# A change to a kernel

A Trainium2 kernel in raw Bass. Each change is traced through the code before it is run; then its result is given, and at the end why.

## The inputs

From the reference program:

~~~python
kernel_name = 'mk_prb_d2_jaxref_r8_3534d8'
~~~

The reference program's inputs, by name, type and shape:

~~~text
L0_attn_inputs: float32 [8, 1024, 128]
L0_attn_key_param_tokens: float32 [512, 128]
L0_attn_value_param_tokens: float32 [512, 128]
L0_ffn_norm_scale: float32 [128]
L0_ffn_wg: float32 [128, 16]
L0_ffn_bg: float32 [16]
L0_ffn_w1: float32 [16, 128, 256]
L0_ffn_b1: float32 [16, 256]
L0_ffn_w2: float32 [16, 128, 128]
L0_ffn_b2: float32 [16, 128]
L1_attn_Wq: float32 [128, 128]
L1_attn_Wk: float32 [128, 128]
L1_attn_Wv: float32 [128, 128]
L1_attn_Wb: float32 [128, 4]
L1_attn_conv_q_w: float32 [128, 1, 4]
L1_attn_conv_k_w: float32 [128, 1, 4]
L1_attn_conv_v_w: float32 [128, 1, 4]
L1_attn_rms_w: float32 [32]
L1_attn_Wo: float32 [128, 128]
L1_ffn_w_gate: float32 [352, 128]
L1_ffn_w_up: float32 [352, 128]
L1_ffn_w_down: float32 [128, 352]
~~~

## The kernel

This version passes the check below. Parts that the changes do not touch are left out, as marked.

~~~python
import math
from contextlib import ExitStack
import numpy as np
import concourse.bass as bass
from concourse import mybir
F32 = mybir.dt.float32
F32R = mybir.dt.float32r
BF16 = mybir.dt.bfloat16
I32 = mybir.dt.int32
ALU = mybir.AluOpType
ACT = mybir.ActivationFunctionType
AX = mybir.AxisListType.X
P = 128
BATCH, SEQ, DIM = 8, 1024, 128
TOKENS = BATCH * SEQ
TILE = 512
SUBS = TILE // P
TILES = TOKENS // TILE
# ... lines 19 to 21 left out
EXPERTS, TOPK = 16, 4
# ... lines 23 to 25 left out
HEADS, HD = 4, 32
TAPS = 4
CH = 32
# ... lines 29 to 31 left out
GROUP = 128
GROUPS = SEQ // GROUP
NCH = BATCH * GROUP // CH
CG = GROUP // CH
CHUNKS = SEQ // CH
# ... lines 37 to 41 left out
class Chain:
    def __init__(self, eng, sem, base):
        self.eng, self.sem, self.base, self.n = eng, sem, base, 0
# ... lines 45 to 48 left out
def wait_free(eng, sem, t, per_tile, depth=2):
    if isinstance(t, int) and t < depth:
        return
    eng.wait_ge(sem, (t - (depth - 1)) * per_tile)
# ... lines 53 to 58 left out
def wait_before_product(pe, passed, sem, value):
    pe.wait_ge(sem, value)
    pe.sem_inc(passed, 1)
def sweep(eng, tiles, stages, straight_steps=0):
    most = max(lag for lag, _ in stages)
    first = max(most + 2 + (most % 2), straight_steps)
    def straight(s):
        for lag, stage in stages:
            if 0 <= s - lag < tiles:
                stage(s - lag, (s - lag) % 2)
    for s in range(first):
        straight(s)
    with eng.Fori(first // 2, tiles // 2) as i:
        for u in range(2):
            for lag, stage in stages:
                stage(2 * i + (u - lag), (u - lag) % 2)
    for s in range(tiles, tiles + most):
        straight(s)
# ... lines 77 to 109 left out
def chunks_of(ap, t, u):
    return ap[bass.ds(t // 2 * CG, CG), :, HB * u:HB * u + HB, :].rearrange("c p b t -> p c (b t)")
def by_chunk(ap):
    return ap.rearrange("p (c n) -> p c n", c=CG)
# ... lines 114 to 121 left out
def two_blocks_kernel(nc, x, key, value, norm_scale, wg, bg, w1, b1, w2, b2,
                      Wq, Wk, Wv, Wb, conv_q, conv_k, conv_v, rms_w, Wo, w_gate, w_up, w_down, out):
    with ExitStack() as ctx:
        def keep(name, shape, dt=F32):
            return ctx.enter_context(nc.sbuf_tensor(name, shape, dt))
        def scratch(name, shape, dt=F32):
            return nc.dram_tensor(name, shape, dt, kind="Internal").ap()
        w = dict(
            setup_sems=[],
            late=ctx.enter_context(nc.semaphore("late_loads")),
# ... lines 132 to 144 left out
            upper=keep("upper", [P, 2, CH]),
# ... lines 146 to 155 left out
        kept = dict(
            kq=scratch("kq_scratch", [CHUNKS, P, 2, BATCH, CH]),
# ... lines 158 to 162 left out
            gate=scratch("gate_scratch", [EXPERTS, TOKENS]),
        )
        early = ctx.enter_context(ExitStack())
        def first(name, shape, dt=F32):
            return early.enter_context(nc.sbuf_tensor(name, shape, dt))
# ... lines 168 to 178 left out
        with ExitStack() as front:
            f = dict(
                xmT=front.enter_context(nc.sbuf_tensor("xmT", [P, TOKENS], F32)),
                gate=kept["gate"],
            )
            with ExitStack() as raw:
                def until_experts(name, shape, dt=F32):
                    return raw.enter_context(nc.sbuf_tensor(name, shape, dt))
# ... lines 187 to 196 left out
                    top=until_experts("top", [P, NSUB, 8]),
                )
                turn_pass(nc, w, f, x, value, w1, w2, b2, Wq, Wk, Wv, Wb, conv_q, conv_k, conv_v)
                tokens_pass(nc, w, f)
# ... lines 201 to 208 stand in the diff
        def sb(name, shape, dt=F32):
            return ctx.enter_context(nc.sbuf_tensor(name, shape, dt))
        def sem(name):
            w["setup_sems"].append(ctx.enter_context(nc.semaphore(name)))
            return w["setup_sems"][-1]
# ... lines 214 to 218 left out
        ps = [ctx.enter_context(nc.psum_tensor(f"setup_ps{i}", [P, 512], F32)) for i in range(3)]
        loaded = sem("setup_loaded")
        gpsimd_done, filled = sem("setup_gpsimd"), sem("setup_filled")
        chain_sem, turned, taken = sem("setup_chain"), sem("setup_turned"), sem("setup_taken")
# ... lines 223 to 231 left out
        def _(block):
# ... lines 233 to 257 left out
            def _(pool):
# ... lines 259 to 265 left out
                for h in range(HEADS):
                    rows = slice(HD * h, HD * h + HD)
# ... lines 268 to 311 left out
            def _(pe):
# ... lines 313 to 315 left out
                for c in range(PC):
                    mm = pe.transpose(ps[0][:, P * c:P * c + P], key_rows[:, c, :], ident[:, :])
                mm.then_inc(turned, 1)
                for c in range(PC):
                    mm = pe.matmul(ps[1][:, 0:DIM], key_rows[:, c, :], key_rows[:, c, :], start=(c == 0),
# ... lines 321 to 323 left out
                for s in range(2):
                    mm = pe.transpose(ps[2][:, EXPERTS * s:EXPERTS * s + EXPERTS], b1_split[:, s, :],
# ... lines 326 to 360 left out
def turn_pass(nc, w, f, x, value, w1, w2, b2, Wq, Wk, Wv, Wb, conv_q, conv_k, conv_v):
    with ExitStack() as ctx:
        def sb(name, shape, dt=F32):
            return ctx.enter_context(nc.sbuf_tensor(name, shape, dt))
        def sem(name):
            w["setup_sems"].append(ctx.enter_context(nc.semaphore(name)))
            return w["setup_sems"][-1]
# ... lines 368 to 382 left out
        tr = [ctx.enter_context(nc.psum_tensor(f"turn_m{i}", [P, TILE], F32)) for i in range(2)]
        zl = ctx.enter_context(nc.psum_tensor("turn_z", [P, 2, 512], F32))
        trs = ctx.enter_context(nc.psum_tensor("turn_s", [P, TILE], F32))
        gel = sb("first_gel", [P, PC, TILE])
        ps_w = [ctx.enter_context(nc.psum_tensor(f"first_w{i}", [P, TILE], F32)) for i in range(2)]
        ps_o = ctx.enter_context(nc.psum_tensor("first_o", [P, SUBS, DIM], F32))
# ... lines 389 to 398 left out
        def _(block):
# ... lines 400 to 555 left out
            def _(pe):
                def turn_m(t, u):
# ... lines 558 to 560 left out
                    for j in range(SUBS):
                        mm = pe.transpose(tr[u][:, P * j:P * j + P], xm[u][:, j, :], w["ident"][:, :])
                    mm.then_inc(m_turned, 1)
                def project_z(t, u):
# ... lines 565 to 567 left out
                    for j in range(SUBS):
                        mm = pe.matmul(zl[:, j // 2, (j % 2) * n:(j % 2) * n + n], mT[u][:, P * j:P * j + P],
                                       w["gram_wg"][:, :], start=True, stop=True)
                    mm.then_inc(z_ready, 1)
                def turn_s(t, u):
                    pe.wait_ge(xs_ready, t + 1)
                    wait_free(pe, s_kept, t, 1, depth=1)
                    for j in range(SUBS):
                        mm = pe.transpose(trs[:, P * j:P * j + P], xs[u][:, j, :], w["ident"][:, :])
# ... lines 577 to 587 left out
                def mix(t):
# ... lines 589 to 592 left out
                    for j in range(SUBS):
                        for c in range(PC):
                            mm = pe.matmul(ps_o[:, j, :], gel[:, c, P * j:P * j + P], w["value"][:, c, :],
# ... lines 596 to 602 left out
def tokens_pass(nc, w, f):
    with ExitStack() as ctx:
        def sb(name, shape, dt=F32):
            return ctx.enter_context(nc.sbuf_tensor(name, shape, dt))
        def sem(name):
            return ctx.enter_context(nc.semaphore(name))
# ... lines 609 to 614 left out
        ps_o = [ctx.enter_context(nc.psum_tensor(f"tok_o{i}", [P, SUBS, DIM], F32)) for i in range(2)]
        ps_g = ctx.enter_context(nc.psum_tensor("tok_g", [EXPERTS, TILE], F32))
        ps_f = ctx.enter_context(nc.psum_tensor("tok_f", [P, TILE], F32))
# ... lines 618 to 638 left out
        def _(block):
# ... lines 640 to 735 left out
            def _(pe):
# ... lines 737 to 743 left out
                def turn_weights(s):
# ... lines 745 to 750 left out
                    for c, (at, n) in enumerate(FCH):
                        if i < 2:
                            mm = pe.transpose(ps_f[:, at:at + n], gu_q[0:n, 3 * i + c, :], w["ident"][0:n, 0:n])
                        else:
                            mm = pe.transpose(ps_f[0:n, P * c:P * c + P], down_q[:, at:at + n], w["ident"][:, :])
                    mm.then_inc(w_turned, 1)
                def turn_gates(tile):
# ... lines 758 to 761 left out
                    for j in range(SUBS):
                        mm = pe.transpose(ps_g[:, P * j:P * j + P], cum2[:, SUBS * tile + j, :], w["ident"][:, :])
                    mm.then_inc(g_turned, 1)
                def mix(n):
# ... lines 766 to 768 left out
                    for j in range(SUBS):
                        for c in range(PC):
                            mm = pe.matmul(ps_o[n % 2][:, j, :], gel[n % 2][:, c, P * j:P * j + P], w["value"][:, c, :],
# ... lines 772 to 787 left out
                    sp.dma_start(f["gate"][:, TILE * tile:TILE * tile + TILE], gateT[tile % 2][:, :])\
# ... lines 789 to 792 left out
def experts_pass(nc, w, f):
    with ExitStack() as ctx:
        def sb(name, shape, dt=F32):
            return ctx.enter_context(nc.sbuf_tensor(name, shape, dt))
        def sem(name):
            return ctx.enter_context(nc.semaphore(name))
# ... lines 799 to 813 left out
        ps_y = [ctx.enter_context(nc.psum_tensor(f"moe_y{i}", [P, SUBS, DIM], F32)) for i in range(2)]
# ... lines 815 to 859 left out
        def _(block):
# ... lines 861 to 877 left out
            def _(pe):
                def up(t, parity, e):
# ... lines 880 to 917 left out
                def turn_y(t, parity):
                    pe.wait_ge(y_copied, t + 1)
                    for j in range(SUBS):
                        mm = pe.transpose(ps_y[parity][:, j, :], yT[:, P * j:P * j + P], w["ident"][:, :])
# ... lines 922 to 999 left out
            def _(dve):
# ... lines 1001 to 1051 left out
                def step(t, parity, e, more):
# ... lines 1053 to 1072 left out
                    if isinstance(t, int) and t == TILES - 1 and e == 12:
                        dve.wait_ge(counted, SUBS * t)
                        second_stats(dve, Chain(dve, stats_chain, 0), w, slice(0, SUBS * t)).then_inc(stats_ready, 1)
# ... lines 1076 to 1083 left out
                    count(TILES - 1)
                    dve.wait_ge(counted, NSUB)
                    dve.wait_ge(weights_lo, 4)
                split_tile(0, 0)
# ... lines 1088 to 1094 stand in the diff
        def sem(name):
            return ctx.enter_context(nc.semaphore(name))
        HIST = TAPS - 1
        NT = TILE // CH
# ... lines 1099 to 1116 left out
        v_cols, v_rows = sb("v_cols", [P, TILE]), [sb(f"v_rows{i}", [P, TILE]) for i in range(2)]
        v_weighed = sem("v_weighed")
        ps_n = ctx.enter_context(nc.psum_tensor("prj_n", [P, TILE], F32))
        ps_q = ctx.enter_context(nc.psum_tensor("prj_q", [P, TILE], F32))
# ... lines 1121 to 1126 stand in the diff
        xq_scaled, q_sized, q_over_ready = sem("xq_scaled"), sem("q_sized"), sem("q_over_ready")
        xn_ready, xq_ready, n_turned, q_turned = sem("xn_ready"), sem("xq_ready"), sem("n_turned"), sem("q_turned")
        nT_ready, qT_ready, q_stored = sem("nT_ready"), sem("qT_ready"), [sem(f"q_stored{i}") for i in range(2)]
        convolved, squashed, beta_ready = sem("convolved"), sem("squashed"), sem("beta_ready")
        squared, to_square, inverted = sem("squared"), sem("to_square"), sem("n_inverted")
        out_ready, stored = sem("prj_out_ready"), [sem(f"prj_stored{i}") for i in range(2)]
        query_stored = [sem(f"query_stored{i}") for i in range(2)]
# ... lines 1134 to 1136 left out
        last_columns = slice(SUBS * (TILES - 1), NSUB)
# ... lines 1138 to 1140 left out
        def _(block):
# ... lines 1142 to 1155 left out
            def _(dve):
# ... lines 1157 to 1219 left out
                def divide_k(t, u):
                    dve.wait_ge(inverted, t + 1)
                    r = k_rows[u][:, :].rearrange("p (n d) -> p n d", d=HD)
                    dve.tensor_tensor(r, r, inv[:, :].unsqueeze(2).to_broadcast([P, NT, HD]), ALU.mult)\
# ... lines 1224 to 1233 left out
                    dve.wait_ge(nT_ready, t + 1)
                    wait_free(dve, convolved, t, 4)
                    dve.tensor_tensor(nT_lo[u][:, :, HIST:], by_batch(ps_n), nT_hi[u][:, :, HIST:], ALU.subtract)\
                       .then_inc(nT_lo_ready, 1)
# ... lines 1238 to 1243 stand in the diff
                    act.activation(part[:, :, 0:HIST], w["ident"][:, 0:HB * HIST].rearrange("p (b t) -> p b t", b=HB),
                                   ACT.Copy, scale=0.0).then_inc(no_past, 1)
                def normalise(t, u):
                    if isinstance(t, int) and t == 2:
# ... lines 1248 to 1254 left out
                def square(t, u):
                    for k, rows in enumerate((k_rows[u], q_rows)):
                        act.wait_ge(to_square, 2 * t + k + 1)
                        act.activation(sq[k][:, :], rows[:, :], ACT.Square).then_inc(squared, 1)
# ... lines 1259 to 1272 left out
                def squash(which):
                    def stage(t, u):
# ... lines 1275 to 1278 left out
                        for k in which:
                            act.wait_ge(convolved, 4 * t + k + 1)
                            to = (chunks_by_batch(q_out[u][:, :]), silu_k[u][:, :], silu_v[u][:, :], tanh_b[u][:, :])[k]
                            bank = tokens_by_batch(ps_k[k][:, :]) if k == 0 else ps_k[k][:, :]
                            act.activation(to, bank, ACT.Silu if k < 3 else ACT.Tanh,
                                           scale=1.0 if k < 3 else 0.5).then_inc(squashed, 1)
                    return stage
                def betas(t, u):
                    act.wait_ge(squashed, 4 * t + 4)
                    act.activation(beta[u][:, :], tanh_b[u][:, :], ACT.Identity, scale=0.5, bias=half[:, 0:1])\
                       .then_inc(beta_ready, 1)
                def keep_past(t, u):
                    if not (isinstance(t, int) and t < 2):
                        act.wait_ge(convolved, 4 * (t - 1))
                        act.wait_ge(nT_lo_ready, t - 1)
                        for part in (nT_hi[u], nT_lo[u]):
                            act.activation(part[:, :, 0:HIST], part[:, :, GROUP:], ACT.Copy).then_inc(past, 1)
                def keep_q(t, u):
                    act.wait_ge(q_turned, t + 1)
                    wait_sent(act, q_stored, t, u, 16)
                    act.activation(qT[u][:, :], ps_q[:, :], ACT.Copy).then_inc(qT_ready, 1)
# ... lines 1300 to 1307 stand in the diff
                    pe.wait_ge(xn_ready, (t + 1) * SUBS)
                    if not (isinstance(t, int) and t == 0):
                        pe.wait_ge(nT_lo_ready, t)
                    for j in range(SUBS):
                        mm = pe.transpose(ps_n[:, P * j:P * j + P], xn[u][:, j, :], w["ident"][:, :])
                    mm.then_inc(n_turned, 1)
                def turn_q(t, u):
# ... lines 1315 to 1317 left out
                    for j in range(SUBS):
                        mm = pe.transpose(ps_q[:, P * j:P * j + P], xq[u][:, j, :], w["ident"][:, :])
                    mm.then_inc(q_turned, 1)
                def product(bank, hi, lo, u, j, start, stop):
                    shifted = slice(j, j + GROUP)
# ... lines 1323 to 1325 left out
                def convolve(t, u, which):
# ... lines 1327 to 1331 left out
                    for k in which:
                        if not (isinstance(t, int) and t == 0):
                            pe.wait_ge(squashed, 4 * (t - 1) + k + 1)
                        for j in range(TAPS):
                            mm = product(ps_k[k], conv_hi[:, k, j, :], conv_lo[:, k, j, :], u, j, j == 0,
                                         j == TAPS - 1)
                        mm.then_inc(convolved, 1)
                def betas(t, u):
                    if not (isinstance(t, int) and t == 0):
                        pe.wait_ge(squashed, 4 * t)
                    flat = "p h d -> p (h d)"
                    product(ps_k[3], wb_hi[:, :, :].rearrange(flat), wb_lo[:, :, :].rearrange(flat), u, HIST, True,
# ... lines 1344 to 1353 stand in the diff
                    sp.wait_ge(qT_ready, t + 1)
                    sp.dma_start(kept["xq"][:, bass.ds(TILE * t, TILE)], qT[u][:, :]).then_inc(q_stored[u], 16)
                def store(t, u):
                    sp.wait_ge(out_ready, 2 * t + 2)
                    sp.dma_start(chunks_of(kept["v"], t, u), by_chunk(v_rows[u][:, :])).then_inc(stored[u], 16)
                    sp.dma_start(chunks_of(kept["k"], t, u), by_chunk(k_out[u][:, :])).then_inc(stored[u], 16)
                    sp.dma_start(chunks_of(kept["kr"], t, u), by_chunk(k_rows[u][:, :])).then_inc(stored[u], 16)
                    sp.dma_start(chunks_of(kept["kq"][:, :, 0, :, :], t, u), by_chunk(kb_out[u][:, :]))\
                      .then_inc(stored[u], 16)
                def store_query(t, u):
                    sp.wait_ge(squashed, 4 * t + 1)
                    sp.dma_start(chunks_of(kept["kq"][:, :, 1, :, :], t, u), by_chunk(q_out[u][:, :]))\
                      .then_inc(query_stored[u], 16)
                def load_begun(t, u):
                    if isinstance(t, int) and t == TILES - 1:
                        for i in range(BEGUN):
# ... lines 1370 to 1381 stand in the diff
        def sem(name):
            return ctx.enter_context(nc.semaphore(name))
        def ps(name, shape):
            return ctx.enter_context(nc.psum_tensor(name, shape, F32))
        B = BATCH
        AHEAD = 3 * CG
        kg_in = [sb(f"kg_in{i}", [P, B, CH]) for i in range(2)]
        kqg_in = [sb(f"kqg_in{i}", [P, 2, B, CH]) for i in range(2)]
# ... lines 1390 to 1399 stand in the diff
        tc = [sb(f"tc{i}", [P, B, CH]) for i in range(2)]
        o_buf = [sb(f"o_buf{i}", [P, B, CH]) for i in range(2)]
# ... lines 1402 to 1414 stand in the diff
        st_ready, o_copied = sem("st_ready"), sem("o_copied")
        HALF = 15
        SOLVE = 2 * (CH - 1)
        COLUMNS_AT = (5, 4, 4, 3)
        WARM = 2
# ... lines 1420 to 1425 stand in the diff
        def _(block):
# ... lines 1427 to 1433 stand in the diff
                def load_kq(k):
                    if k >= 2:
                        sp.wait_ge(read_q, WARM + k - 1)
                    sp.dma_start(kq_in[k % 2][:, :, :, :], kept["kq"][k, :, :, :, :]).then_inc(kq_loaded[k % 2], 16)
                def load_v(k):
                    if k >= 2:
                        sp.wait_ge(r_ready, WARM + k - 1)
                    sp.dma_start(v_in[k % 2][:, :, :], kept["v"][k, :, :, :]).then_inc(v_loaded[k % 2], 16)
                def load_rows(k):
                    if k >= 2:
# ... lines 1444 to 1464 stand in the diff
                        load_gram(k + AHEAD + 2)
                    if k + 2 < CHUNKS:
                        load_v(k + 2)
                        load_kq(k + 2)
                        load_rows(k + 2)
                    if k + AHEAD + 3 == CHUNKS:
                        for u in range(2):
                            sp.wait_ge(g_loaded[u], 32 * CHUNKS // 2)
                            sp.sem_inc(g_loaded[u], 32 * AHEAD // 2)
                for u in range(2):
                    sp.wait_ge(o_stored[u], 16 * CHUNKS // 2)
            @block.gpsimd
            def _(pool):
                pool.memset(nothing[:, :], 0.0).then_inc(zeroed, 1)
                fill = Chain(pool, eye_filled, 0)
                fill.step(pool.memset(eye[:, :, :], 0.0))
                fill.step(pool.affine_select(out=eye[:, :, :], in_=eye[:, :, :], compare_op=ALU.not_equal, fill=1.0,
                                             base=0, pattern=[[1, CH], [-1, CH]], channel_multiplier=0))
# ... lines 1483 to 1488 left out
                pool.sem_inc(gram_taken, TAKEN_SEED)
                pool.wait_ge(gram_taken, TAKEN_SEED + CHUNKS)
                pool.sem_inc(gram_taken, AHEAD)
            @block.tensor
            def _(pe):
                def gram(i, p, ahead):
                    wait_before_product(pe, passed, g_loaded[p], 32 * (i + ahead // 2 + 1))
                    wait_before_product(pe, passed, gram_taken, 2 * i + (p + ahead + 1))
                    for b in range(B):
                        for rows in heads():
                            mm = pe.matmul(ps_g[p][rows, b, :, :], kg_in[p][rows, b, :], kqg_in[p][rows, :, b, :],
                                           start=True, stop=True)
                    mm.then_inc(grammed, 1)
                def products(out, stationary, moving, start):
                    for b in range(B):
                        for rows in heads():
                            mm = pe.matmul(out[rows, b, :], stationary[rows, b, :], moving[rows, b, :],
                                           start=start and b == 0, stop=b == B - 1, skip_group_check=True)
                    return mm
                def chunk(i, p):
                    after = 2 * i + (p + 1)
                    wait_before_product(pe, passed, st_ready, after)
                    wait_before_product(pe, passed, kq_loaded[p], 16 * (i + 1))
                    products(ps_r, kq_in[p][:, 0, :, :], ST, True).then_inc(read_k, 1)
                    gram(i, p, FIRST)
                    wait_before_product(pe, passed, tc_ready, after)
                    wait_before_product(pe, passed, r_ready, after)
                    products(ps_m, tc[p], r, True).then_inc(mid_done, 1)
                    wait_before_product(pe, passed, o_copied, after)
                    products(ps_o, kq_in[p][:, 1, :, :], ST, True).then_inc(read_q, 1)
                    wait_before_product(pe, passed, kr_loaded[p], 16 * (i + 1))
                    wait_before_product(pe, passed, mid_ready, after)
                    products(ps_st, kr_in[p], mid, False).then_inc(st_done, 1)
                    wait_before_product(pe, passed, attn_loaded[p], 16 * (i + 1))
                    products(ps_o, attn[p], mid, False).then_inc(out_done, 1)
# ... lines 1524 to 1530 stand in the diff
                    for p in range(2):
                        chunk(i, p)
            @block.scalar
            def _(act):
                def set_eye(g):
                    if g >= 3:
                        act.wait_ge(t_ready, g - 2)
                    act.activation(tinv[g % 3][:, :, :], eye[:, :, :], ACT.Copy).then_inc(eyed, 1)
                def copy_gram(q):
                    g, c = q // CG, q % CG
                    if c == 0 and g >= 1:
                        act.wait_ge(l_turned, g)
                    act.wait_ge(grammed, q + 1)
                    act.activation(lt[:, :, B * c:B * c + B].rearrange("p j n -> p n j"), ps_g[q % 2][:, :, 0, :],
                                   ACT.Copy).then_inc(lt_copied, 1)
                def copy_t(k):
                    g, c = k // CG, k % CG
# ... lines 1548 to 1550 left out
                    act.activation(tc[k % 2][:, :, :], tt[g % 2][:, B * c:B * c + B, :], ACT.Copy).then_inc(tc_ready, 1)
                def step(k):
                    if k + AHEAD < CHUNKS:
                        copy_gram(k + AHEAD)
                    act.wait_ge(mid_done, WARM + k + 1)
                    act.wait_ge(out_done, WARM + k)
                    act.activation(mid[:, :, :], ps_m[:, 0:B, :], ACT.Copy).then_inc(mid_ready, 1)
                    act.wait_ge(read_q, WARM + k + 1)
                    act.wait_ge(st_done, WARM + k + 1)
                    act.activation(ST[:, :, :], ps_st[:, 0:B, :], ACT.Copy).then_inc(st_ready, 1)
                    if (k + 1) % CG:
                        copy_t(k + 1)
                    if k >= 2:
                        act.wait_ge(o_stored[k % 2], 16 * (k // 2))
                    act.wait_ge(out_done, WARM + k + 1)
                    act.activation(o_buf[k % 2][:, :, :], ps_o[:, 0:B, :], ACT.Copy).then_inc(o_copied, 1)
                    if (k + 1) % CG == 0 and k + 1 < CHUNKS:
                        copy_t(k + 1)
                    act.wait_ge(o_copied, SEEDED + k + 1)
                    act.dma_start(kept["o"][k, :, :, :], o_buf[k % 2][:, :, :]).then_inc(o_stored[k % 2], 16)
                    if k in (CHUNKS - 5, CHUNKS - 4):
# ... lines 1572 to 1579 stand in the diff
                    copy_gram(q)
                copy_t(0)
                for k in range(CHUNKS):
                    if k % CG == 0 and k // CG + 3 < GROUPS:
                        set_eye(k // CG + 3)
                    step(k)
                for h in range(2):
                    ffn.size_h(act, 1, 1, h)
            @block.vector
            def _(dve):
                def take_gram(q):
# ... lines 1591 to 1603 stand in the diff
                    m, n = j + 1, CH - 1 - j
                    if j > 0:
                        dve.wait_ge(solve[g % 2], SOLVE * (g // 2) + 2 * j)
                    dve.tensor_tensor(prod[g % 2][:, m:, 0:m], lower[g % 3][:, m:, j:m].to_broadcast([P, n, m]),
                                      tinv[g % 3][:, j:m, 0:m].to_broadcast([P, n, m]), ALU.mult)\
                       .then_inc(solve[g % 2], 1)
                def subtract(g, j):
                    m = j + 1
                    dve.wait_ge(solve[g % 2], SOLVE * (g // 2) + 2 * j + 1)
                    dve.tensor_tensor(tinv[g % 3][:, m:, 0:m], tinv[g % 3][:, m:, 0:m], prod[g % 2][:, m:, 0:m],
                                      ALU.subtract).then_inc(solve[g % 2], 1)
# ... lines 1615 to 1619 left out
                def turn_t(g):
                    dve.wait_ge(solve[g % 2], SOLVE * (g // 2 + 1))
# ... lines 1622 to 1665 left out
                def scan(g):
                    late, soon, ahead = g + 1, g + 2, g + 3
                    second = iter(range(HALF, CH - 1))
                    first = iter(range(HALF))
                    for c in range(CG):
                        residue(CG * g + c)
                        for i in range(COLUMNS_AT[c] if late < GROUPS else 0):
                            if soon < GROUPS and (c, i) != (CG - 1, COLUMNS_AT[c] - 1):
                                eliminate((late, next(second)), (soon, next(first)))
                            else:
                                eliminate((late, next(second)))
                            if i == 1 and ahead < GROUPS:
                                take_gram(CG * ahead + c)
                        ffn_beside(CG * g + c)
                    if ahead < GROUPS:
# ... lines 1681 to 1689 stand in the diff
                    take_gram(CG + c)
                eliminate((0, CG))
                turn_gram(1)
                start = CG + 1
                for j in range(HALF):
                    eliminate((0, start + j), (1, j))
                    if j in (1, 2):
                        take_gram(2 * CG + j - 1)
                for j in range(start + HALF, CH - 1):
                    eliminate((0, j))
                    if j - start - HALF < CG - WARM:
                        take_gram(2 * CG + WARM + j - start - HALF)
# ... lines 1702 to 1705 left out
BEGUN = 2
class Ffn:
    NB = FFN // FP4
    def __init__(self, nc, ctx, w):
        def sb(name, shape, dt=F32):
            return ctx.enter_context(nc.sbuf_tensor(name, shape, dt))
        def sem(name):
            return ctx.enter_context(nc.semaphore(name))
        self.w = w
        self.x_in = [sb(f"x_in{i}", [P, TILE]) for i in range(2)]
        self.gated = [sb(f"gated{i}", [P, SUBS, FFN]) for i in range(2)]
        self.lifted = [sb(f"lifted{i}", [P, SUBS, FFN]) for i in range(2)]
        self.hid = [sb(f"hid_f{i}", [P, SUBS, FFN]) for i in range(2)]
        self.size, self.over = sb("h_size", [P, SUBS, FFN]), sb("h_over", [P, SUBS, FFN])
        self.minus_c = sb("minus_c", [P, 1])
        self.h_scale, self.h_inv = sb("h_scale", [P, SUBS * self.NB]), sb("h_inv", [P, SUBS * self.NB])
        self.x_loaded = [sem(f"x_in_loaded{i}") for i in range(2)]
        self.up, self.silued, self.joined = sem("ffn_up"), sem("silued"), sem("joined")
        self.gate_up, self.up_copied = sem("ffn_gate_up"), sem("up_copied")
        self.h_scaled, self.h_sized, self.h_over, self.c_set = (
            sem("h_scaled"), sem("h_sized"), sem("h_over_ready"), sem("c_set"))
        self.h_chain, self.h_ready, self.round_chain = sem("h_chain"), sem("h_ready"), sem("h_round_chain")
# ... lines 1728 to 1736 left out
    def up_proj(self, pe, t, u, subtiles, banks):
        wait_landed(pe, self.x_loaded, t, u, 16)
        for j in subtiles:
            for a, read, done in ((0, self.silued, self.gate_up), (1, self.up_copied, self.up)):
                if not (isinstance(t, int) and t == 0 and j < 2):
                    pe.wait_ge(read, SUBS * t + j - 1)
                pe.matmul(banks[a][j % 2][:, 0:FFN], self.x_in[u][:, P * j:P * j + P], self.w["wgu"][:, a, :],
                          start=True, stop=True).then_inc(done, 1)
    def silu(self, act, t, u, subtiles, banks):
        wait_free(act, self.joined, t, 1)
        for j in subtiles:
            act.wait_ge(self.gate_up, SUBS * t + j + 1)
            act.activation(self.gated[u][:, j, :], banks[0][j % 2][:, 0:FFN], ACT.Silu).then_inc(self.silued, 1)
            act.wait_ge(self.up, SUBS * t + j + 1)
            act.activation(self.lifted[u][:, j, :], banks[1][j % 2][:, 0:FFN], ACT.Copy).then_inc(self.up_copied, 1)
# ... lines 1752 to 1792 left out
        dve.scalar_tensor_tensor(x, self.half(self.over, h), FP4_SHIFT * FP4_ONE, x, ALU.add, ALU.subtract)\
           .then_inc(self.round_chain, 1)
    def multiply_h(self, dve, t, u, h):
        dve.wait_ge(self.round_chain, 4 * t + 3 + h)
# ... lines 1797 to 1802 stand in the diff
            stage(t, u, *parts)
    return run
def finish_pass(nc, w, kept, ffn, out):
    with ExitStack() as ctx:
        def sb(name, shape, dt=F32):
            return ctx.enter_context(nc.sbuf_tensor(name, shape, dt))
        def sem(name):
            return ctx.enter_context(nc.semaphore(name))
        def ps(name, shape):
            return ctx.enter_context(nc.psum_tensor(name, shape, F32))
        NT = TILE // CH
        o_in = [sb(f"o_in{i}", [P, TILE]) for i in range(2)]
        rows, sq = sb("o_rows", [P, TILE]), sb("o_sq", [P, TILE])
# ... lines 1816 to 1820 left out
        ps_u = [[ps(f"fin_{a}{i}", [P, 512]) for i in range(2)] for a in "gu"]
        ps_h = [ps(f"fin_h{c}", [P, TILE]) for c in range(3)]
        ps_f = ps("fin_f", [P, SUBS, DIM])
        o_loaded = [sem(f"o_loaded{i}") for i in range(2)]
        divided, squared, inverted = sem("o_divided"), sem("o_squared"), sem("o_inverted")
        o_chain, o_ready = sem("o_chain"), sem("o_ready")
        h_turned, h_copied = sem("h_turned"), sem("h_copied")
        down, final, stored = sem("ffn_down"), sem("final"), [sem(f"fin_stored{i}") for i in range(2)]
        acc = w["acc"]
        @nc_block(nc)
        def _(block):
            @block.gpsimd
            def _(pool):
                def invert_o(t, u):
                    pool.wait_ge(o_chain, 2 * t + 2)
                    pool.tensor_tensor(inv[:, :], m2[:, :], w["minus_half"][:, 0:1].to_broadcast([P, NT]), ALU.pow).then_inc(inverted, 1)
                sweep(pool, TILES, [(1, invert_o)])
            @block.sync
# ... lines 1839 to 1849 stand in the diff
                                 .rearrange("a p b d -> p (a b) d"), result[u][:, :, :]).then_inc(stored[u], 16)
                sweep(sp, TILES, [(0, load), (2, store)])
                for u in range(2):
                    sp.wait_ge(stored[u], 16 * TILES // 2)
            @block.tensor
            def _(pe):
                def up_proj(t, u, subtiles):
                    ffn.up_proj(pe, t, u, subtiles, ps_u)
                def turn_h(t, u):
# ... lines 1859 to 1861 left out
                    for c, (at, n) in enumerate(FCH):
                        for j in range(SUBS):
                            mm = pe.transpose(ps_h[c][0:n, P * j:P * j + P], hid[u][:, j, at:at + n],
                                              w["ident"][:, :])
                        mm.then_inc(h_turned, 1)
                def project(t, u):
# ... lines 1868 to 1871 left out
                    for j in range(SUBS):
# ... lines 1873 to 1876 left out
                        for c, (at, n) in enumerate(FCH):
                            mm = pe.matmul(ps_f[:, j, :], hT[c][0:n, P * j:P * j + P], w["wd"][0:n, c, :],
# ... lines 1879 to 1883 left out
            def _(act):
                def silu(t, u, subtiles):
                    ffn.silu(act, t, u, subtiles, ps_u)
# ... lines 1887 to 1971 left out
~~~

## The check

Each version is built for the chip and then run in the instruction-level simulator with its race detector on. The run must end, and the outputs must be finite and agree with the reference within bounds. A version can fail by a data race, a semaphore race, a deadlock, NaN or inf, wrong values, a read of memory that it has not written, or a refusal by the build. The simulator fills memory that was never written with NaN and refuses most reads of bytes that still belong to an earlier tile.

## Change 1, to the kernel above

~~~diff
--- before.py
+++ after.py
@@ -201,8 +201,9 @@
             experts_pass(nc, w, f)
         early.close()
         ffn = Ffn(nc, ctx, w)
-        project_pass(nc, w, kept, ffn)
-        delta_pass(nc, w, kept, ffn)
+        grams = Grams(nc, ctx)
+        project_pass(nc, w, kept, ffn, grams)
+        delta_pass(nc, w, kept, ffn, grams)
         finish_pass(nc, w, kept, ffn, out)
 def setup_pass(nc, w, x, key, norm_scale, wg, bg, b1, rms_w, Wo, w_gate, w_up, w_down):
     with ExitStack() as ctx:
@@ -1088,7 +1089,7 @@
                 split(0)
                 split(1)
                 tiles(step, tail, dve)
-def project_pass(nc, w, kept, ffn):
+def project_pass(nc, w, kept, ffn, grams):
     with ExitStack() as ctx:
         def sb(name, shape, dt=F32):
             return ctx.enter_context(nc.sbuf_tensor(name, shape, dt))
@@ -1121,6 +1122,10 @@
         ps_k = [ctx.enter_context(nc.psum_tensor(f"prj_{i}", [P, TILE], F32)) for i in range(4)]
         ps_u = [[ctx.enter_context(nc.psum_tensor(f"prj_{a}", [P, TILE], F32)), late]
                 for a, late in (("gate", ps_n), ("up", ps_q))]
+        kg_first = [sb(f"kg_first{c}", [P, BATCH, CH]) for c in range(CG)]
+        kqg_first = [sb(f"kqg_first{c}", [P, 2, BATCH, CH]) for c in range(CG)]
+        def gram_bank(c):
+            return ps_k[c][:, :].rearrange("p (b a i) -> p b a i", b=BATCH, a=2)
         stats_chain, stats_ready = sem("stats3_chain"), sem("stats3_ready")
         stats_rooted, stats_shifted = sem("stats3_rooted"), sem("stats3_shifted")
         quant_chain, round_chain, head_chain = sem("quant_chain"), sem("round_chain"), sem("head_chain")
@@ -1238,6 +1243,13 @@
                 sweep(dve, TILES, [(2, heads_turn), (2, sum_k), (0, quant_max), (2, turn_v), (2, sum_q), (0, quant_scale),
                                    (0, quant_invert), (0, quant_divide), (0, lower_n), (2, divide_k), (2, turn_back),
                                    (0, quant_add), (2, times_beta), (0, quant_subtract), (0, quant_multiply)])
+                for c in range(CG):
+                    dve.wait_ge(grams.copied, c + 1)
+                    dve.tensor_tensor(grams.attn[:, c, :, :], gram_bank(c)[:, :, 1, :],
+                                      w["upper"][:, 1, :].unsqueeze(1).to_broadcast([P, BATCH, CH]), ALU.mult)\
+                       .then_inc(grams.taken, 1)
+                dve.transpose(grams.lower[:, :, :].rearrange("p c i -> p (c i)"),
+                              grams.lt[:, :, :].rearrange("p c n -> p (c n)")).then_inc(grams.turned, 1)
             @block.scalar
             def _(act):
                 for part in nT_hi + nT_lo:
@@ -1300,8 +1312,11 @@
                 act.wait_ge(no_past, 6)
                 sweep(act, TILES, [(3, square), (1, keep_past), (1, keep_n), (2, squash((0,))), (0, normalise), (1, size),
                                    (2, squash((1,))), (2, keep_q), (2, squash((2, 3))), (2, betas)])
-                for t in range(BEGUN):
-                    ffn.silu(act, t, t, range(SUBS), ps_u)
+                for c in range(CG):
+                    act.wait_ge(grams.made, c + 1)
+                    act.activation(grams.lt[:, :, BATCH * c:BATCH * c + BATCH].rearrange("p j n -> p n j"),
+                                   gram_bank(c)[:, :, 0, :], ACT.Copy).then_inc(grams.copied, 1)
+                ffn.silu(act, 0, 0, range(SUBS), ps_u)
             @block.tensor
             def _(pe):
                 def turn(t, u):
@@ -1344,10 +1359,18 @@
                             True).then_inc(convolved, 1)
                 sweep(pe, TILES, [(1, lambda t, u: convolve(t, u, (0,))), (0, turn), (1, turn_q),
                                   (1, lambda t, u: convolve(t, u, (1, 2))), (1, betas)])
+                pe.wait_ge(squashed, 4 * TILES)
+                for c in range(CG):
+                    pe.wait_ge(grams.loaded[c % 2], 32 * (c // 2 + 1))
+                    for b in range(BATCH):
+                        for h in range(HEADS):
+                            rows = slice(HD * h, HD * h + HD)
+                            mm = pe.matmul(gram_bank(c)[rows, b, :, :], kg_first[c][rows, b, :],
+                                           kqg_first[c][rows, :, b, :], start=True, stop=True)
+                    mm.then_inc(grams.made, 1)
                 pe.wait_ge(nT_lo_ready, TILES)
                 pe.wait_ge(qT_ready, TILES)
-                for t in range(BEGUN):
-                    ffn.up_proj(pe, t, t, range(SUBS), ps_u)
+                ffn.up_proj(pe, 0, 0, range(SUBS), ps_u)
             @block.sync
             def _(sp):
                 def store_q(t, u):
@@ -1370,12 +1393,19 @@
                             sp.wait_ge(q_stored[i], 16 * (TILES // 2 - 1))
                             sp.dma_start(ffn.x_in[i][:, :], kept["xq"][:, TILE * i:TILE * i + TILE])\
                               .then_inc(ffn.x_loaded[i], 16)
-                sweep(sp, TILES, [(1, store_query), (1, store_q), (1, load_begun), (2, store)])
+                        for i in range(2):
+                            sp.wait_ge(query_stored[i], 16 * (TILES // 2 - 1))
+                            sp.wait_ge(stored[i], 64 * (TILES // 2 - 1))
+                        for c in range(CG):
+                            sp.dma_start(kg_first[c][:, :, :], kept["k"][c, :, :, :]).then_inc(grams.loaded[c % 2], 16)
+                            sp.dma_start(kqg_first[c][:, :, :, :], kept["kq"][c, :, :, :, :])\
+                              .then_inc(grams.loaded[c % 2], 16)
+                sweep(sp, TILES, [(1, store_query), (1, store_q), (2, store), (1, load_begun)])
                 for u in range(2):
                     sp.wait_ge(q_stored[u], 16 * TILES // 2)
                     sp.wait_ge(stored[u], 64 * TILES // 2)
                     sp.wait_ge(query_stored[u], 16 * TILES // 2)
-def delta_pass(nc, w, kept, ffn):
+def delta_pass(nc, w, kept, ffn, grams):
     with ExitStack() as ctx:
         def sb(name, shape, dt=F32):
             return ctx.enter_context(nc.sbuf_tensor(name, shape, dt))
@@ -1390,10 +1420,10 @@
         kq_in = [sb(f"kq_in{i}", [P, 2, B, CH]) for i in range(2)]
         kr_in = [sb(f"kr_in{i}", [P, B, CH]) for i in range(2)]
         v_in = [sb(f"v_in{i}", [P, B, CH]) for i in range(2)]
-        attn_made = sb("attn_made", [P, 4 * CG, B, CH])
+        attn_made = sb("attn_made", [P, 3 * CG, B, CH])
         attn = [sb(f"attn{i}", [P, B, CH]) for i in range(2)]
-        lt = sb("lt", [P, CH, NCH])
-        lower = [sb(f"lower{i}", [P, CH, CH]) for i in range(3)]
+        lt = grams.lt
+        lower = [grams.lower] + [sb(f"lower{i}", [P, CH, CH]) for i in (1, 2)]
         tinv = [sb(f"tinv{i}", [P, CH, CH]) for i in range(3)]
         prod = [sb(f"solve_prod{i}", [P, CH, CH]) for i in range(2)]
         tt = [sb(f"tt{i}", [P, NCH, CH]) for i in range(2)]
@@ -1402,13 +1432,15 @@
         ST, r, mid = (sb(name, [P, B, HD]) for name in ("ST", "r", "mid"))
         nothing, zeroed = sb("nothing", [P, B * HD], BF16), sem("dl_zeroed")
         eye, eye_filled = sb("eye", [P, CH, CH]), sem("eye_filled")
+        ps_u = [[ps(f"dl_{a}{i}", [P, TILE]) for i in range(1)] * 2 for a in ("gate", "up")]
         ps_g = [ps(f"dl_g{i}", [P, B, 2, CH]) for i in range(2)]
         ps_r, ps_m, ps_o, ps_st = (ps(f"dl_{name}", [P, 2 * B, HD]) for name in ("r", "m", "o", "st"))
-        g_loaded, kq_loaded, kr_loaded, v_loaded, attn_loaded, o_stored = (
+        g_loaded = grams.loaded
+        kq_loaded, kr_loaded, v_loaded, attn_loaded, o_stored = (
             [sem(f"dl_{name}{i}") for i in range(2)]
-            for name in ("g_loaded", "kq_loaded", "kr_loaded", "v_loaded", "attn_loaded", "o_stored"))
-        grammed, gram_taken, lt_copied = sem("grammed"), sem("gram_taken"), sem("lt_copied")
-        l_turned, eyed, solve = sem("l_turned"), sem("eyed"), [sem(f"solve{i}") for i in range(2)]
+            for name in ("kq_loaded", "kr_loaded", "v_loaded", "attn_loaded", "o_stored"))
+        grammed, gram_taken, lt_copied, l_turned = grams.made, grams.taken, grams.copied, grams.turned
+        eyed, solve = sem("eyed"), [sem(f"solve{i}") for i in range(2)]
         t_ready, tc_ready, passed = sem("t_ready"), sem("tc_ready"), sem("dl_passed")
         read_k, read_q, r_ready = sem("read_k"), sem("read_q"), sem("r_ready")
         mid_done, mid_ready, st_done, out_done = sem("mid_done"), sem("mid_ready"), sem("st_done"), sem("out_done")
@@ -1420,6 +1452,10 @@
         SEEDED = 1 + WARM
         TAKEN_SEED = 2
         FIRST = AHEAD - WARM
+        def attn_of(q):
+            if q // CG % 4 == 0:
+                return grams.attn[:, q % CG, :, :]
+            return attn_made[:, (q // CG % 4 - 1) * CG + q % CG, :, :]
         def heads():
             return [slice(HD * h, HD * h + HD) for h in range(HEADS)]
         @nc_block(nc)
@@ -1427,7 +1463,7 @@
             @block.sync
             def _(sp):
                 def load_gram(q):
-                    if q >= 2:
+                    if q >= CG + 2:
                         sp.wait_ge(grammed, q - 1)
                     sp.dma_start(kg_in[q % 2][:, :, :], kept["k"][q, :, :, :]).then_inc(g_loaded[q % 2], 16)
                     sp.dma_start(kqg_in[q % 2][:, :, :, :], kept["kq"][q, :, :, :, :]).then_inc(g_loaded[q % 2], 16)
@@ -1444,21 +1480,21 @@
                         sp.wait_ge(out_done, WARM + k - 1)
                     sp.dma_start(kr_in[k % 2][:, :, :], kept["kr"][k, :, :, :]).then_inc(kr_loaded[k % 2], 16)
                     sp.wait_ge(gram_taken, TAKEN_SEED + k + 1)
-                    sp.dma_start(attn[k % 2][:, :, :], attn_made[:, k % (4 * CG), :, :]).then_inc(attn_loaded[k % 2], 16)
-                load_gram(0)
-                load_gram(1)
+                    sp.dma_start(attn[k % 2][:, :, :], attn_of(k)).then_inc(attn_loaded[k % 2], 16)
+                load_gram(CG)
+                load_gram(CG + 1)
+                for q in range(CG + 2, 2 * CG):
+                    load_gram(q)
                 for k in range(2):
                     load_kq(k)
                     load_v(k)
-                for q in range(2, 6):
-                    load_gram(q)
                 for k in range(2):
                     load_rows(k)
                 for u in range(2):
                     for landed in (kq_loaded, kr_loaded, attn_loaded):
                         sp.wait_ge(landed[u], 16)
                         sp.sem_inc(landed[u], 16)
-                for q in range(6, AHEAD + 2):
+                for q in range(2 * CG, AHEAD + 2):
                     load_gram(q)
                 for k in range(CHUNKS):
                     if k + AHEAD + 2 < CHUNKS:
@@ -1524,7 +1560,8 @@
                 pe.wait_ge(zeroed, 1)
                 pe.matmul(ps_st[:, 0:B, :].rearrange("p b v -> p (b v)"), nothing[:, 0:P], nothing[:, :],
                           start=True, stop=False, skip_group_check=True)
-                with pe.Fori(0, FIRST // 2) as i:
+                ffn.up_proj(pe, 1, 1, range(SUBS), ps_u)
+                with pe.Fori(CG // 2, FIRST // 2) as i:
                     for p in range(2):
                         gram(i, p, 0)
                 with pe.Fori(0, (WARM + CHUNKS) // 2) as i:
@@ -1572,8 +1609,7 @@
                         ffn.size_h(act, 0, 0, k - (CHUNKS - 5))
                 act.wait_ge(eye_filled, 2)
                 set_eye(0)
-                for q in range(CG):
-                    copy_gram(q)
+                ffn.silu(act, 1, 1, range(SUBS), ps_u)
                 set_eye(1)
                 set_eye(2)
                 for q in range(CG, AHEAD):
@@ -1591,13 +1627,14 @@
                     if q >= 4 * CG:
                         dve.wait_ge(attn_loaded[q % 2], 16 * ((q - 4 * CG) // 2 + 2))
                     dve.wait_ge(lt_copied, q + 1)
-                    dve.tensor_tensor(attn_made[:, q % (4 * CG), :, :], ps_g[q % 2][:, :, 1, :],
+                    dve.tensor_tensor(attn_of(q), ps_g[q % 2][:, :, 1, :],
                                       w["upper"][:, 1, :].unsqueeze(1).to_broadcast([P, B, CH]), ALU.mult)\
                        .then_inc(gram_taken, 1)
                 def turn_gram(g):
-                    dve.wait_ge(lt_copied, CG * (g + 1))
-                    dve.transpose(lower[g % 3][:, :, :].rearrange("p c i -> p (c i)"),
-                                  lt[:, :, :].rearrange("p c n -> p (c n)")).then_inc(l_turned, 1)
+                    if g > 0:
+                        dve.wait_ge(lt_copied, CG * (g + 1))
+                        dve.transpose(lower[g % 3][:, :, :].rearrange("p c i -> p (c i)"),
+                                      lt[:, :, :].rearrange("p c n -> p (c n)")).then_inc(l_turned, 1)
                     dve.wait_ge(l_turned, g + 1)
                     dve.wait_ge(eyed, g + 1)
                 def multiply(g, j):
@@ -1681,9 +1718,7 @@
                         turn_gram(ahead)
                     if late < GROUPS:
                         turn_t(late)
-                dve.wait_ge(gram_taken, TAKEN_SEED)
-                for c in range(CG):
-                    take_gram(c)
+                dve.wait_ge(gram_taken, TAKEN_SEED + CG)
                 turn_gram(0)
                 for c in range(CG):
                     eliminate((0, c))
@@ -1797,6 +1832,18 @@
         dve.wait_ge(self.h_chain, 4 * t + 4)
         x = self.grouped(u, h)
         dve.tensor_tensor(x, x, self.spread(self.h_scale, h), ALU.mult).then_inc(self.h_ready, 1)
+class Grams:
+    def __init__(self, nc, ctx):
+        def sb(name, shape):
+            return ctx.enter_context(nc.sbuf_tensor(name, shape, F32))
+        def sem(name):
+            return ctx.enter_context(nc.semaphore(name))
+        self.lt = sb("lt", [P, CH, NCH])
+        self.lower = sb("lower0", [P, CH, CH])
+        self.attn = sb("attn_first", [P, CG, BATCH, CH])
+        self.loaded = [sem(f"dl_g_loaded{i}") for i in range(2)]
+        self.made, self.taken, self.copied = sem("grammed"), sem("gram_taken"), sem("lt_copied")
+        self.turned = sem("l_turned")
 def not_begun(stage, *parts):
     def run(t, u):
         if not (isinstance(t, int) and t < BEGUN):
@@ -1839,11 +1886,11 @@
             def _(sp):
                 def load(t, u):
                     cols = bass.ds(TILE * t, TILE)
-                    wait_free(sp, divided, t, 1)
-                    sp.dma_start(by_chunk(o_in[u][:, :]), chunks_of(kept["o"], t, u)).then_inc(o_loaded[u], 16)
                     if not (isinstance(t, int) and t < BEGUN):
                         wait_free(sp, ffn.up, t, SUBS)
                         sp.dma_start(ffn.x_in[u][:, :], kept["xq"][:, cols]).then_inc(ffn.x_loaded[u], 16)
+                    wait_free(sp, divided, t, 1)
+                    sp.dma_start(by_chunk(o_in[u][:, :]), chunks_of(kept["o"], t, u)).then_inc(o_loaded[u], 16)
                 def store(t, u):
                     sp.wait_ge(final, t + 1)
                     sp.dma_start(out.rearrange("b (g p) d -> g p b d", p=P)[bass.ds(t // 2, 1), :, HB * u:HB * u + HB, :]
~~~

### Trace

**Step 1. The diff, hunk by hunk.**
- Driver: `Grams(nc, ctx)` is built after `Ffn` and passed to both passes.
- `project_pass` setup: four `kg_first`, four `kqg_first`, and `gram_bank(c)` viewing `ps_k[c]`.
- Its DVE: four masks into `grams.attn`, one transpose into `grams.lower`.
- Its ACT: four copies into `grams.lt`; `ffn.silu` for tile 0 only.
- Its PE: wait on `squashed`, four grams, `ffn.up_proj` for tile 0 only.
- Its SP: new waits, eight loads on `grams.loaded[c % 2]`, and `store` ahead of `load_begun`.
- `delta_pass` setup: shared `lt`, `lower[0]` and semaphores, a 12-slot `attn_made`, `attn_of`, and new `ps_u` with one bank each for gate and up.
- `delta_pass` engines: SP gram loads start at 4. PE adds `up_proj(1, 1)` and starts grams at `CG // 2`. ACT adds `silu(1, 1)`. DVE skips the first group.
- `finish_pass`: the two loads change order.

**Step 2. Space.** PSUM in `project_pass`: `ps_n`, `ps_q`, four `ps_k`, `prj_gate` and `prj_up` make 8 banks, and none is added. In `delta_pass`: `ps_g` 2, r/m/o/st 4, new `ps_u` 2, total 8. It fits exactly. In SBUF, `project_pass` gains 4 KiB each for `lt`, `lower0`, `attn_first` and the `kg_first` set, and 8 KiB for the `kqg_first` set, 24 KiB in all. The total cannot be formed, since many allocations are left out.

**Step 3. Are the stores of chunks 0 to 3 landed before they are loaded?** `chunks_of` puts tiles 0 and 1 in chunks 0..3. `load_begun(15)` runs at s = 16, after `store(14)`. It waits `stored[i] >= 64 * 7 = 448`. For i = 1 the stores issued are tiles 1..13, seven of them, so 448 is the full total. For i = 0 there are eight issued, and 448 is unambiguous only if tile 14's writers waited for the earlier seven; those lines are left out. The same holds for `query_stored`. No fault can be shown here.

**Step 4. Are the `ps_k` banks free for the grams?** PE waits `squashed >= 64`. ACT's last `squash` reads of the four banks bring the count to 64, so every reader is done. Writer to reader: `made` c+1 to ACT, `copied` c+1 to DVE. ACT and DVE touch one bank in turn. The transpose follows `copied >= 4`, so `lt` is complete. This part is ordered.

**Step 5. Do the gram loads meet the PE waits without ambiguity?** SP runs, with no wait inside the loop:
`for c in range(CG): sp.dma_start(kg_first[c]...).then_inc(grams.loaded[c % 2], 16)` and the matching `kqg_first[c]` load.
- c = 0: two DMAs on `loaded[0]`, adding 32.
- c = 1: two on `loaded[1]`.
- c = 2: two more on `loaded[0]`, final 64.
- c = 3: two more on `loaded[1]`, final 64.

PE waits `grams.loaded[c % 2] >= 32 * (c // 2 + 1)`: for c = 0, `loaded[0] >= 32`.

Is something holding c = 2's loads back until c = 0's have landed? In `delta_pass` the matching load has `sp.wait_ge(grammed, q - 1)`, which keeps just one pair per parity outstanding. Here nothing of the kind stands: all eight DMAs are issued back to back. The Trainium skill, on why a DMA adds 16, says each participating engine posts its own +1, and that two DMAs in flight sharing one semaphore can let a wait pass before the earlier one has landed; it also says completion is not FIFO per issuing engine. So 32 on `loaded[0]` may consist of c = 2's increments while part of `kg_first[0]` is still unwritten. The same applies to `loaded[1] >= 32` for c = 1. The PE's earlier wait, `squashed >= 64`, is an ACT count and says nothing of these DMAs. The wait can be met by different increments: a semaphore race, in `project_pass`.

**Step 6. Counts carried into `delta_pass`.** After the first pass `made`, `taken` and `copied` are 4, `turned` is 1, and each `loaded` is 64. `load_gram(4)` brings `loaded[0]` to 96; PE `gram(2, 0, 0)` waits 32 * 3 = 96. `gram_taken` is 4 + 2 = 6 against a wait of 5. q = 6 waits 7, which is q = 4's take. `load_gram(6)` waits `grammed >= 5`, so again one pair per parity is in flight. DVE's wait for `TAKEN_SEED + CG` is 6. `turn_gram(0)` finds `l_turned` at 1. No cycle appears.

**Step 7. `attn_of`.** Groups 0 and 4 use `grams.attn`; groups 1..3 and 5..7 use `attn_made` slots 0..11. For q = 16 the writer waits `attn_loaded[0] >= 32`: seed 16 plus chunk 0's load 16, so slot 0 has been read. This matches the old 16-slot ring.

**Step 8. Does `up_proj(1, 1)` suit the new `ps_u`?** `[[ps(...) for i in range(1)] * 2 ...]` makes `banks[a][0]` and `banks[a][1]` the same tensor. `up_proj` waits `pe.wait_ge(read, SUBS * t + j - 1)`, the value for two alternating banks. With t = 1:
- j = 0: `silued >= 3`, already 4 from tile 0.
- j = 1: `silued >= 4`, already met. PE overwrites the gate bank, while ACT's read of j = 0 only raises `silued` to 5 when done.
- j = 2: `silued >= 5`, leaving j = 1's read unguarded.
- j = 3: `silued >= 6`, likewise.

The up bank behaves the same through `up_copied`. No printed wait orders matmul j = 1 after ACT's read of j = 0. This is a data race and bank conflict, independent of schedule, in the later pass.

**Step 9. `finish_pass` order.** Loading `x_in` before waiting on `divided` moves only a wait on `ffn.up`. For t = 2 it needs `up` at 4 * (2 - 1) = 4, already reached with tiles 0 and 1 done. This closes.

**Step 10. Weighing.** Two faults stand. The shared load semaphore comes first, in `project_pass`, and holds on the structure of the code: four DMAs in flight on a semaphore waited on at half its total. The single-bank `ps_u` race comes later, in `delta_pass`, and would be reported as a data race if the first were not flagged. The forecast is a semaphore race, with a data race as the main alternative.

Verdict before the run: it fails with a semaphore race (chance of passing: 4 in 100).

### Result

The version failed with a semaphore race.

~~~text
SemaphoreRace: PE (I-7710) waits for semaphore $208 dl_g_loaded0 >= 32, which can be met by SP (I-7996) (incremented it to 16), SP (I-7997) (incremented it to 32) and also by SP (I-8000) (incremented it to 48), SP (I-8001) (incremented it to 64): on hardware the wait may pass after either.
~~~

## Trying a fix

Step 5 found it: PE I-7710 is the `dl_g_loaded0 >= 32` wait for c = 0; I-7996 and I-7997 are c = 0's loads, I-8000 and I-8001 are c = 2's. Waiting for the total, 64, mends both parities. Step 8's single-bank waits are mended in `Ffn`.

~~~diff
--- before.py
+++ after.py
@@ -1362,5 +1362,5 @@
                 pe.wait_ge(squashed, 4 * TILES)
                 for c in range(CG):
-                    pe.wait_ge(grams.loaded[c % 2], 32 * (c // 2 + 1))
+                    pe.wait_ge(grams.loaded[c % 2], 16 * CG)
                     for b in range(BATCH):
                         for h in range(HEADS):
@@ -1433,5 +1433,5 @@
         nothing, zeroed = sb("nothing", [P, B * HD], BF16), sem("dl_zeroed")
         eye, eye_filled = sb("eye", [P, CH, CH]), sem("eye_filled")
-        ps_u = [[ps(f"dl_{a}{i}", [P, TILE]) for i in range(1)] * 2 for a in ("gate", "up")]
+        ps_u = [[ps(f"dl_{a}", [P, TILE])] for a in ("gate", "up")]
         ps_g = [ps(f"dl_g{i}", [P, B, 2, CH]) for i in range(2)]
         ps_r, ps_m, ps_o, ps_st = (ps(f"dl_{name}", [P, 2 * B, HD]) for name in ("r", "m", "o", "st"))
@@ -1774,7 +1774,8 @@
         for j in subtiles:
             for a, read, done in ((0, self.silued, self.gate_up), (1, self.up_copied, self.up)):
-                if not (isinstance(t, int) and t == 0 and j < 2):
-                    pe.wait_ge(read, SUBS * t + j - 1)
-                pe.matmul(banks[a][j % 2][:, 0:FFN], self.x_in[u][:, P * j:P * j + P], self.w["wgu"][:, a, :],
+                depth = len(banks[a])
+                if not (isinstance(t, int) and t == 0 and j < depth):
+                    pe.wait_ge(read, SUBS * t + (j + 1 - depth))
+                pe.matmul(banks[a][j % depth][:, 0:FFN], self.x_in[u][:, P * j:P * j + P], self.w["wgu"][:, a, :],
                           start=True, stop=True).then_inc(done, 1)
     def silu(self, act, t, u, subtiles, banks):
@@ -1782,7 +1783,7 @@
         for j in subtiles:
             act.wait_ge(self.gate_up, SUBS * t + j + 1)
-            act.activation(self.gated[u][:, j, :], banks[0][j % 2][:, 0:FFN], ACT.Silu).then_inc(self.silued, 1)
+            act.activation(self.gated[u][:, j, :], banks[0][j % len(banks[0])][:, 0:FFN], ACT.Silu).then_inc(self.silued, 1)
             act.wait_ge(self.up, SUBS * t + j + 1)
-            act.activation(self.lifted[u][:, j, :], banks[1][j % 2][:, 0:FFN], ACT.Copy).then_inc(self.up_copied, 1)
+            act.activation(self.lifted[u][:, j, :], banks[1][j % len(banks[1])][:, 0:FFN], ACT.Copy).then_inc(self.up_copied, 1)
     def size_h(self, act, t, u, h):
         act.wait_ge(self.h_scaled, 2 * t + h + 1)
~~~

Each parity gets four loads of 16, so 64 needs them all, and the loads wait on nothing from the grams. With one bank, `up_proj(1, 1)` waits for 4 + j reads, which ACT supplies without a cycle; two-bank callers keep their counts. No space is added. The main risk is a left-out line: tile 1's join in `delta_pass` may lack a wait on the moved `silu`, or the early `stored` waits may be ambiguous. Chance of passing: 80 in 100.

The patched version passed the check.

The run confirms that the message is gone and nothing hidden behind it showed; the patched version was not run on a chip. Waiting for 64 cures the fault, but gives up the chance to start gram 0 or 1 before its parity's second pair lands. The waits in `Ffn` were not tested alone, so the run does not prove that hunk. The join named in the forecast rests on left-out lines.

## Why change 1 failed

A DMA wait proves a particular load landed only when no other load in flight can supply its count. The Trainium skill's DMA page gives the reason: every engine that takes part in a load posts its own +1 when its own share has landed. That page records stale reads on trn2, so a chip could feed unlanded bytes of `kg_first[0]` or `kqg_first[0]` to the matmul (not run). Before the change, `sp.wait_ge(grammed, q - 1)` in `load_gram` held each next pair of a parity.

The trace in hindsight. The forecast of a semaphore race was right, and step 5 decided it.

One slip stands in step 3. It says "The same holds for `query_stored`", after counting seven issued stores for i = 1. `store_query(15)` runs before `load_begun(15)`, so eight are issued on both parities against a wait of 16 * 7 = 112. That step also rested on left-out lines. The patched version keeps those waits and drew no report, which settles the doubt for the simulator only.

Step 8's second fault, one bank listed twice in `ps_u`, recounts correctly (waits 3, 4, 5, 6), but no run reported it. The patched version keeps one bank each for gate and up and waits for 4, 5, 6, 7 instead.

To carry over. When a change prefetches several buffers by DMA without a wait between them, compare each wait on their shared semaphore with everything that may be in flight on it. A wait below that total proves no particular load landed, unless the increments it leaves out are ordered after the wait or after the increments it counts.
